# A change to a kernel

A Trainium2 kernel in raw Bass. Each change is traced through the code before it is run; then its result is given, and at the end why.

## The inputs

From the reference program:

~~~python
kernel_name = 'mk_flamingo_gated_d4_seqx_r8_2bd6b6'
~~~

The reference program's inputs, by name, type and shape:

~~~text
x: float32 [4, 512, 128]
ctx_1024: float32 [4, 77, 128]
mask_1x1xSxS2_ik0: int32 [1, 1, 512, 77]
g_xattn: float32 [4]
g_ffn: float32 [4]
L0_xattn_Wq: float32 [1024, 128]
L0_xattn_Wk: float32 [1024, 128]
L0_xattn_Wv: float32 [1024, 128]
L0_xattn_Wu: float32 [128, 1024]
L0_xattn_bu: float32 [128]
L0_xattn_qn_w: float32 [64]
L0_xattn_qn_b: float32 [64]
L0_xattn_kn_w: float32 [64]
L0_xattn_kn_b: float32 [64]
L0_ffn_W1: float32 [128, 512]
L0_ffn_b1: float32 [512]
L0_ffn_W2: float32 [512, 128]
L0_ffn_b2: float32 [128]
L1_xattn_gamma_media: float32 [128]
L1_xattn_beta_media: float32 [128]
L1_xattn_gamma_lat: float32 [128]
L1_xattn_beta_lat: float32 [128]
L1_xattn_Wq: float32 [128, 1024]
L1_xattn_bq: float32 [1024]
L1_xattn_Wkv: float32 [128, 2048]
L1_xattn_bkv: float32 [2048]
L1_xattn_Wo: float32 [1024, 128]
L1_xattn_bo: float32 [128]
L1_ffn_gate_w: float32 [128, 8]
L1_ffn_fc_w: float32 [8, 128, 512]
L1_ffn_proj_w: float32 [8, 512, 128]
L2_xattn_Wq: float32 [128, 128]
L2_xattn_Wkv: float32 [256, 128]
L2_xattn_Wo: float32 [128, 128]
L2_ffn_cn_w1: float32 [128, 128]
L2_ffn_cn_b1: float32 [128]
L2_ffn_cn_w2: float32 [128, 64]
L2_ffn_cn_b2: float32 [64]
L2_ffn_cn_w3: float32 [64, 32]
L2_ffn_cn_b3: float32 [32]
L2_ffn_cn_w4: float32 [32, 1]
L2_ffn_cn_b4: float32 [1]
L2_ffn_gc_w1: float32 [128, 64]
L2_ffn_gc_b1: float32 [64]
L2_ffn_gc_w2: float32 [64, 32]
L2_ffn_gc_b2: float32 [32]
L2_ffn_gc_w3: float32 [32, 1]
L2_ffn_gc_b3: float32 [1]
L2_ffn_adaptive_range: float32 [1]
L3_xattn_wq_w: float32 [128, 128]
L3_xattn_wq_b: float32 [128]
L3_xattn_wk_w: float32 [128, 128]
L3_xattn_wk_b: float32 [128]
L3_xattn_wv_w: float32 [128, 128]
L3_xattn_wv_b: float32 [128]
L3_xattn_wo_w: float32 [128, 128]
L3_xattn_wo_b: float32 [128]
L3_ffn_Wr: float32 [128, 8]
L3_ffn_br: float32 [8]
L3_ffn_W1: float32 [8, 128, 512]
L3_ffn_b1: float32 [8, 512]
L3_ffn_W2: float32 [8, 512, 128]
L3_ffn_b2: float32 [8, 128]
~~~

## The kernel

This version passes the check below. Parts that the changes do not touch are left out, as marked.

~~~python
from contextlib import ExitStack
import numpy as np
import concourse.bass as bass
from concourse import mybir
B, L, D = 4, 512, 128
# ... lines 6 to 11 stand in the diff
PC = 8
EPS = 1e-5
NEG = -1e9
ALU = mybir.AluOpType
ACT = mybir.ActivationFunctionType
# ... lines 17 to 23 stand in the diff
W_L2 = [("wq2", 128), ("wqr2", 128), ("wk2", 128), ("wkr2", 128), ("wv2", 128), ("wo2", 128),
        ("cw1", 128), ("cw2", 128), ("cw3", 128), ("cw4", 128), ("gw1", 64), ("gw2", 32), ("gw3", 128),
        ("twist", 128), ("cos", 512), ("sin", 512), ("block", 16), ("before", 64), ("gate1", 8)]
W_L3 = [("wq3", 128), ("wk3", 128), ("wv3", 128), ("wo3", 128), ("gate3", 8)]
# ... lines 28 to 35 stand in the diff
        out[name] = (at, n)
        at += n
    return out, at
class Signal:
    def __init__(self, sem, known, it, name, order=None, credit=0):
        self.sem, self.known, self.it, self.credit = sem, known.setdefault(name, {}), it, credit
# ... lines 42 to 44 left out
    def mark(self, *event):
        self.n += 1
        assert event not in self.seen
        self.seen[event] = self.n
        return self.sem, 1
    def at(self, *event):
        return self.value(self.order.get(event, 1) + self.credit)
    def value(self, n):
        it = self.it[0]
        return (self.sem, n if isinstance(it, int) else it * self.known.get("total", 0) + n)
# ... lines 55 to 62 left out
def schedule():
    big, turn, gen = Rotor(S0, S1), Rotor(T0, T1), Rotor(G0, G1)
    wide = Rotor(S0, S1, T0, T1)
    st = []
    def do(kind, *args):
        st.append((kind, args))
# ... lines 69 to 72 left out
        do("norm_apply", l, s)
    def norm_turn(l, s):
# ... lines 75 to 99 stand in the diff
        norm(l + 1, 1)
    def project(l, s):
        do("project", l, s, gen())
    for s in range(NS):
        norm(0, s)
# ... lines 105 to 112 stand in the diff
            slot = big()
            do("queries0", *tiles[n], slot)
# ... lines 115 to 120 left out
        before = slot
# ... lines 122 to 156 left out
    def moe(l, s):
# ... lines 158 to 160 left out
        for e in range(E + 1):
# ... lines 162 to 166 left out
            if e:
                do("expert_out", l, s, e - 1, gen())
    for s in range(NS):
        moe(3, s)
# ... lines 171 to 179 stand in the diff
    for c in range(3):
        twists = {}
# ... lines 182 to 186 left out
                    do("couple", s, c, twists[4, s])
    for s in range(NS):
# ... lines 189 to 196 stand in the diff
    return st
def program(nc, dram, known):
    steps = schedule()
    it = [0]
    signals = {}
    with ExitStack() as ctx:
        def sb(name, shape, dt=F32):
            return ctx.enter_context(nc.sbuf_tensor(name, shape, dt))
        def signal(name, order=None, credit=0):
            signals[name] = Signal(ctx.enter_context(nc.semaphore(name)), known, it, name, order, credit)
            return signals[name]
        W = {}
# ... lines 209 to 216 left out
        vcols, nv = columns(VECS)
        vec = sb("vec", [128, nv])
        rcols, nr = columns(ROWS)
        rows = sb("rows", [E, nr])
        def V(name, i=0, p=128):
            a = vcols[name][0] + i
            return vec[0:p, a:a + 1]
        def R(name, p=1):
            a, n = rcols[name]
            return rows[0:p, a:a + n]
        ident = W["ident"]
        ones = sb("ones", [1, 128])
# ... lines 229 to 231 left out
        moe = sb("moe", [128, 8192])
        centre = sb("centre", [128, 16])
        scaled = sb("scaled", [128, 16])
# ... lines 235 to 240 stand in the diff
        stat = sb("stat", [128, NS, NT, 6])
        mv = sb("mv", [128, NS, NT, 2])
# ... lines 243 to 245 left out
        mmv = sb("mmv", [KEYS, NS, 4])
        mn = sb("mn", [KEYS, NS, 128])
# ... lines 248 to 258 stand in the diff
        gt = sb("gt", [128, NS, 8, NT * E])
        gl = sb("gl", [128, NS, 8])
        psum = ctx.enter_context(nc.psum_tensor("psum", [128, 8 * 512], F32))
        qT0 = [a[:, 0:4096].rearrange("p (m q) -> p m q", m=8) for a in (arenaA, moe)]
        sq = arenaC[:, 0:1024]
# ... lines 264 to 280 stand in the diff
        unit_probs = [probs[:, i * 616:(i + 1) * 616] for i in range(4)]
        row_probs = [probs[:, i * 589:(i + 1) * 589] for i in range(8)]
        def slot(i, cols=None, p=128, at=0, p0=0):
            base = 1024 * i if i < 2 else 2048 + 512 * (i - 2)
            cols = cols if cols is not None else (1024 if i < 2 else 512)
            return psum[p0:p0 + p, base + at:base + at + cols]
        def scores_of(i):
            return slot(i).rearrange("p (r c) -> p r c", r=2)[:, :, 0:4 * KEYS]
# ... lines 289 to 294 stand in the diff
        loaded_ctx = signal("loaded_ctx")
        stored = signal("stored")
# ... lines 297 to 301 left out
        filled = [signal(f"filled_{i}") for i in range(6)]
        free = [signal(f"free_{i}", order=f"filled_{i}", credit=1) for i in range(6)]
# ... lines 304 to 313 left out
        exp_ready = signal("exp_ready")
        rsum_ready = signal("rsum_ready")
        probs_ready = signal("probs_ready")
# ... lines 317 to 324 stand in the diff
        heads_ready = signal("heads_ready")
        mean_ready = signal("mean_ready")
        coup_ready = signal("coup_ready")
        def tensor_did(*event):
            for i in range(6):
                if event in known[f"filled_{i}"]:
                    return filled[i].at(*event)
            return filled[0].at(*event)
        def reader_did(*event):
            for i in range(6):
                if event in known[f"filled_{i}"]:
                    return free[i].at(*event)
            return free[0].at(*event)
# ... lines 338 to 343 stand in the diff
        def _(sp):
            sp.dma_start(vec[:], dram["vec"]).then_inc(loaded_small.sem, 16)
            sp.dma_start(rows[:], dram["rows"]).then_inc(loaded_small.sem, 16)
            sp.dma_start(mask[:], dram["mask"]).then_inc(loaded_small.sem, 16)
            with sp.Fori(0, PAIRS) as pair:
                it[0] = pair
                sp.wait_ge(stored.sem, pair * (16 * NS) + 16)
                sp.dma_start(x[:].rearrange("p s t d -> p (s t d)"),
                             dram["x"][:, bass.ds(pair * (NS * L), NS * L)]).then_inc(loaded_x.sem, 16)
# ... lines 353 to 359 stand in the diff
                for s in range(NS):
                    sp.wait_ge(*reader_did("out", 7, s, E - 1))
# ... lines 362 to 364 left out
            sp.wait_ge(stored.sem, 16 * NS * PAIRS + 16)
        @block.tensor
        def _(pe):
            used = [0] * 6
            def take(i):
                used[i] += 1
                pe.wait_ge(*free[i].value(used[i]))
            def read(i, *event):
                if event not in known[f"filled_{i}"]:
                    pe.wait_ge(*reader_did(*event))
            def mm(out, lhsT, rhs, start=True, stop=True):
                return nc.tensor.matmul(out, lhsT, rhs, start=start, stop=stop)
            def tr(out, in_, p):
                return nc.tensor.transpose(out, in_, ident[0:p, 0:p])
            def norm_turn(l, s, i):
                pe.wait_ge(*xn_ready.at(l, s))
                take(i)
                for t in range(NT):
                    last = tr(slot(i, 128, at=128 * t), xn[:, s, t, :], 128)
                last.then_inc(*filled[i].mark("norm", l, s))
            def values0(s, h, i):
# ... lines 386 to 394 stand in the diff
                take(i)
                lhs, p, w = (ctxT[:, s * KEYS:(s + 1) * KEYS], KEYS, "wk0") if k == 4 else \
# ... lines 397 to 408 left out
            def scores(l, s, hf, t, i):
                if l == 0:
                    read(i, "tq", s, 3, 1)
                else:
                    pe.wait_ge(*(rotated.at(l, s) if l == 4 else reader_did("q", l, s)))
# ... lines 414 to 420 left out
                else:
                    for r in range(2):
                        h = 4 * (2 * hf + r)
                        last = mm(slot(i, 4 * KEYS, at=512 * r), rot[s][:, 0, t * 128:(t + 1) * 128],
# ... lines 425 to 458 stand in the diff
                    for m in range(n):
                        last = mm(out, oT[:, s if n == 1 else m, t * 128:(t + 1) * 128], W[w][:, m * 128:(m + 1) * 128],
# ... lines 461 to 464 left out
            def hidden(l, s, e, f, i):
# ... lines 466 to 468 left out
                elif e == 0 and f == 0:
                    pe.wait_ge(loaded_moe.sem, it[0] * 32 + (16 if l == 3 else 32))
# ... lines 471 to 473 left out
                mm(slot(i, L), W[w][:, c:c + 128], xnT[:, s, :]).then_inc(*filled[i].mark("hid", l, s, e, f))
# ... lines 475 to 486 left out
            def ffn_out(s, i):
                out_of(1, s, 0, i, "f0b", "b2_0")
            def expert_out(l, s, e, i):
# ... lines 490 to 528 left out
            def mix_values1(s, h, i):
# ... lines 530 to 537 left out
                last.then_inc(*filled[i].mark("pv1", s, h))
# ... lines 539 to 548 left out
            def gate_bias(s, i):
# ... lines 550 to 553 left out
                last.then_inc(*filled[i].mark("gT", s))
                read(i, "gT", s)
                take(i)
# ... lines 557 to 563 stand in the diff
                read(i, "norm", l, s)
                take(i)
# ... lines 566 to 578 stand in the diff
                mm(slot(i, 1, 64), W["gw1"], gl[:, s, 0:1]).then_inc(*filled[i].mark("g", s, 0))
                read(i, "g", s, 0)
                take(i)
                pe.sem_inc(held_pe.sem, 1)
                mm(slot(i, 1, 32), W["gw2"][0:64, :], gl[0:64, s, 1:2]).then_inc(*filled[i].mark("g", s, 1))
                read(i, "g", s, 1)
                take(i)
                mm(slot(i, 1), W["gw3"][0:32, :], gl[0:32, s, 2:3]).then_inc(*filled[i].mark("g", s, 2))
            def cycle(s, c, stage, i):
                src = xnT[:, s, :] if c == 0 else cur[:, s, :]
# ... lines 589 to 604 left out
            def cycle_out(s, i):
# ... lines 606 to 627 left out
        def _(act):
            def f(out, in_, func, **kw):
                return nc.scalar.activation(out, in_, func, **kw)
            def norm_turn(l, s, i):
                act.wait_ge(*filled[i].at("norm", l, s))
                if l == 2:
                    last = f(xnT[:, s, :], slot(i, L), ACT.Identity, scale=V("gl"), bias=V("bl"))
                else:
                    last = f(xnT[:, s, :], slot(i, L), ACT.Copy)
                last.then_inc(*free[i].mark("norm", l, s))
# ... lines 638 to 645 left out
            def turn_queries(s, k, n, h, i):
                p = KEYS if k == 4 else 128
                act.wait_ge(*filled[i].at("tq", s, k, h))
                src = slot(i).rearrange("p (m c) -> p m c", m=4)[:, :, 0:p] if k < 4 else \
                    slot(i)[:, :].rearrange("p (m c) -> p m c", m=4)[:, :, 0:KEYS]
                if k == 4:
                    act.wait_ge(*kbd0_clear.at(s))
                    for r in range(2):
                        half, a, b = slice(64 * r, 64 * r + 64), vcols["kw"][0], vcols["kb"][0]
                        last = f(kbd0[s][half, 4 * h:4 * h + 4, r, :], src[half, :, :], ACT.Identity,
                                 scale=vec[half, a:a + 1], bias=vec[half, b:b + 1])
                else:
# ... lines 658 to 681 stand in the diff
                      7: dict(func=ACT.Relu, bias=V("b1_3", 4 * e + fi))}[l]
# ... lines 683 to 688 left out
            def values1(s, c, h, i):
# ... lines 690 to 692 left out
                act.wait_ge(*filled[i].at("v1", s, c, h))
                f(v1[0:p, c, 512 * h:512 * h + 512], slot(i, 512, p), ACT.Copy).then_inc(*free[i].mark("v1", s, c, h))
            def media_keys1(s, h, i):
                act.wait_ge(*filled[i].at("km1", s, h))
                for m in range(4):
                    last = f(kmedia[:, 4 * h + m, :], slot(i, KEYS, at=KEYS * m), ACT.Identity,
                             bias=V("bk1", 4 * h + m))
# ... lines 700 to 747 left out
            f(gates_t[:, :], vec[:, a:a + 8], ACT.Tanh).then_inc(gates_tanh.sem, 1)
# ... lines 749 to 756 left out
        def _(pool):
# ... lines 758 to 760 left out
                    .then_inc(*rstd_ready.mark(l, s, again))
# ... lines 762 to 777 stand in the diff
                    .then_inc(*mrstd_ready.mark(s))
# ... lines 779 to 784 left out
            def normalise(l, s, hf, t, k):
                pool.wait_ge(*rsum_ready.at(l, s, hf, t))
                pr = unit_probs[k % 4].rearrange("p (h k) -> p h k", h=8)
# ... lines 788 to 794 stand in the diff
                it[0] = pair
# ... lines 796 to 800 left out
        def _(dve):
            auto = [0]
            def link(ins):
                auto[0] += 1
                ins.then_inc(*dve_step.mark("link", auto[0]))
                dve.wait_ge(*dve_step.at("link", auto[0]))
            v = nc.vector
            def norm_stats(l, s):
                if l == 0 and s == 0:
                    dve.wait_ge(loaded_x.sem, it[0] * 16 + 16)
# ... lines 811 to 813 left out
                dve.sem_inc(held_dve.sem, 1)
# ... lines 815 to 835 left out
            def media_norm(s):
                if s == 0:
                    dve.wait_ge(loaded_ctx.sem, it[0] * 32 + 32)
                link(v.bn_stats(mstat[:, s, :], ctx_rows[:, s, :]))
                dve.sem_inc(held_dve.sem, 1)
                link(v.bn_aggr(mmv[:, s, 0:2], mstat[:, s, :]))
                v.tensor_scalar(mmv[:, s, 2:3], mmv[:, s, 1:2], EPS, None, ALU.add).then_inc(*mvar_ready.mark(s))
                dve.wait_ge(*mrstd_ready.at(s))
                v.tensor_scalar(mn[:, s, :], ctx_rows[:, s, :], mmv[:, s, 0:1], mmv[:, s, 3:4],
# ... lines 845 to 852 stand in the diff
                link(v.tensor_reduce(hn[0:p, 0, :], sq[0:p, :].rearrange("p (h d) -> p h d", h=16), AX, ALU.add))
                v.tensor_scalar(hn[0:p, 1 + 2 * (TILES0.index((s, k)) % 2), :], hn[0:p, 0, :], 1.0 / DH0, EPS, ALU.mult, ALU.add)\
# ... lines 855 to 864 left out
            def less_max(l, s, hf, t, i, k):
                dve.wait_ge(*filled[i].at("sc", l, s, hf, t))
                sc = scores_of(i).rearrange("p r (j k) -> p r j k", j=4)
                if l == 6:
                    m = mask[:, t * KEYS:(t + 1) * KEYS]
                    dve.sem_inc(held_dve.sem, 1)
                    for r in range(2):
                        last = v.copy_predicated(
# ... lines 873 to 887 stand in the diff
                v.scalar_tensor_tensor(xs, slot(i, L), gates_t[:, l:l + 1], xs, ALU.mult, ALU.add)\
                    .then_inc(*free[i].mark(*label))
                dve.wait_ge(*free[i].at(*label))
            def project(l, s, i):
                add_to_x(l, s, i, ("proj", l, s))
            def ffn_out(s, i):
                add_to_x(1, s, i, ("out", 1, s, 0))
            def cycle_out(s, i):
                add_to_x(5, s, i, ("cyo", s))
            def expert_out(l, s, e, i):
# ... lines 898 to 904 left out
            def values1(s, c, h, i):
# ... lines 906 to 911 stand in the diff
                dve.wait_ge(*filled[i].at("k1", s, h))
                v.tensor_scalar(kh[:, h % 2, :], slot(i, L), V("bk1", h), None, ALU.add).then_inc(*free[i].mark("k1", s, h))
            def softmax1(s, h, t, i):
                k = 4 * (h % 2) + t
                dve.wait_ge(*filled[i].at("s1", s, h, t))
                v.tensor_reduce(nmax[:, t, 0:1], slot(i, 589), AX, ALU.max, negate=True).then_inc(*nmax_ready.mark(s, h, t))
                if t or h:
                    scale_row(s, *((h, t - 1) if t else (h - 1, 3)))
            def scale_row(s, h, t):
                k = 4 * (h % 2) + t
                dve.wait_ge(*reader_did("s1", s, h, t))
# ... lines 923 to 925 left out
            def turn_probs1(s, h, c, i):
# ... lines 927 to 931 left out
                v.tensor_copy(pT1[h % 2][:, c, :], slot(i, 512)).then_inc(*free[i].mark("tp1", s, h, c))
            def mix_values1(s, h, i):
                dve.wait_ge(*filled[i].at("pv1", s, h))
                v.tensor_scalar(oT[:, h, :], slot(i, L), V("bv1", h), None, ALU.add).then_inc(*free[i].mark("pv1", s, h))
            def logits(l, s, i):
# ... lines 937 to 940 left out
                v.tensor_tensor(gt[:, s, 0, :].rearrange("p (t e) -> p t e", t=NT), lg,
                                mx.unsqueeze(2).broadcast_to([128, NT, E]), ALU.add).then_inc(*free[i].mark("logits", l, s))
# ... lines 943 to 981 left out
            def gate_bias(s, i):
                dve.wait_ge(*filled[i].at("gT", s))
                v.tensor_copy(gT[:, :], slot(i, 512, E)).then_inc(*free[i].mark("gT", s))
                dve.wait_ge(*filled[i].at("gb", s))
# ... lines 986 to 1007 stand in the diff
                    dve.wait_ge(*filled[k].at("qr", l, s))
                    dve.wait_ge(*free[j].at("q", l, s))
                    dve.wait_ge(*heads_ready.at(l, s))
                    v.tensor_tensor(rt[:, 1, :], slot(k, L), W["sin"], ALU.mult).then_inc(*free[k].mark("qr", l, s))
                    dve.wait_ge(*free[k].at("qr", l, s))
                    v.tensor_tensor(rt[:, 0, :], rt[:, 0, :], rt[:, 1, :], ALU.add).then_inc(*rotated.mark(l, s))
# ... lines 1014 to 1019 stand in the diff
                v.tensor_scalar(gl[:, s, 0:1], gl[:, s, 4:5], 1.0 / L, None, ALU.mult).then_inc(*mean_ready.mark(s))
                dve.wait_ge(*reader_did("g", s, 2))
                link(v.tensor_scalar(gl[:, s, 5:6], gl[:, s, 3:4], scaled[:, 12:13], 0.1, ALU.mult, ALU.add))
            def couple(s, c, i):
                src = xnT[:, s, :] if c == 0 else cur[:, s, :]
                th = net[:, 4 * s + 3, :]
                dve.wait_ge(*reader_did("cy", s, c, 3))
                link(v.tensor_scalar(th, th, scaled[:, 13:14], gl[:, s, 5:6], ALU.mult, ALU.add))
                dve.wait_ge(*filled[i].at("cy", s, c, 4))
                v.tensor_tensor(th, slot(i, L), th, ALU.mult).then_inc(*free[i].mark("cy", s, c, 4))
                dve.wait_ge(*free[i].at("cy", s, c, 4))
# ... lines 1031 to 1037 stand in the diff
            for i in range(6):
                dve.sem_inc(free[i].sem, 1)
            dve.sem_inc(stored.sem, 16)
            v.memset(ones[:], 1.0).then_inc(consts_ready.sem, 1)
            v.memset(low[:], NEG).then_inc(consts_ready.sem, 1)
            v.memset(arenaB[:], 0.0).then_inc(consts_ready.sem, 1)
# ... lines 1044 to 1046 left out
            v.tensor_scalar(scaled[:, 0:2], vec[:, a:a + 2], 0.125, None, ALU.mult).then_inc(centred_small.sem, 1)
            a = vcols["bq1"][0]
            v.tensor_scalar(scaled[:, 2:10], vec[:, a:a + 8], float(128 ** -0.5), None, ALU.mult).then_inc(centred_small.sem, 1)
            v.tensor_scalar(scaled[:, 10:11], V("cb4"), 0.5, None, ALU.mult).then_inc(centred_small.sem, 1)
            v.tensor_scalar(scaled[:, 11:12], V("gb3"), 0.5, None, ALU.mult).then_inc(centred_small.sem, 1)
            v.tensor_scalar(scaled[:, 12:13], V("ar"), 0.7, None, ALU.mult).then_inc(centred_small.sem, 1)
            v.tensor_scalar(scaled[:, 13:14], V("ar"), 0.3, None, ALU.mult).then_inc(centred_small.sem, 1)
            dve.wait_ge(centred_small.sem, 6)
            dve.sem_inc(consts_ready.sem, 1)
            need(dve, "wq0")
            for n, w in enumerate(("wk0", "wq0")):
                w3 = W[w].rearrange("p (h d) -> p h d", h=16)
                v.tensor_reduce(centre[:], w3, AX, ALU.add).then_inc(centring.sem, 1)
                dve.wait_ge(centring.sem, 3 * n + 1)
                v.tensor_scalar(centre[:], centre[:], -1.0 / DH0, None, ALU.mult).then_inc(centring.sem, 1)
# ... lines 1062 to 1065 left out
                dve.sem_inc(centred.sem, 1)
# ... lines 1067 to 1079 left out
def kernel(**inputs):
# ... lines 1081 to 1103 left out
    twist[96 + q, 32 + q] = -1
    twist[q, 64 + q] = -1
# ... lines 1106 to 1113 stand in the diff
        "wo1": rows_by_tile(a["L1_xattn_Wo"]),
        "gate1": a["L1_ffn_gate_w"],
# ... lines 1116 to 1124 left out
    def col(v):
        v = v.reshape(-1)
        return padded(v[:, None]) if v.size < 128 else v.reshape(-1, 128).T
    def same(v):
        return _np.tile(v.reshape(1, -1), (128, 1))
    gates = _np.stack([a["g_xattn"], a["g_ffn"]], 1).reshape(-1)
    vecs = {
        "qw": col(_np.tile(a["L0_xattn_qn_w"], 2)), "qb": col(_np.tile(a["L0_xattn_qn_b"], 2)),
        "kw": col(_np.tile(a["L0_xattn_kn_w"], 2)), "kb": col(_np.tile(a["L0_xattn_kn_b"], 2)),
        "b1_0": col(a["L0_ffn_b1"]), "gm": col(a["L1_xattn_gamma_media"]), "bm": col(a["L1_xattn_beta_media"]),
        "gl": col(a["L1_xattn_gamma_lat"]), "bl": col(a["L1_xattn_beta_lat"]), "bq1": col(a["L1_xattn_bq"]),
        "bk1": col(a["L1_xattn_bkv"][:1024]), "bv1": col(a["L1_xattn_bkv"][1024:]),
# ... lines 1137 to 1149 stand in the diff
    arrays = {
        "x": a["x"].reshape(B * NT, 128, D).transpose(1, 0, 2).reshape(128, -1),
# ... lines 1152 to 1171 left out
~~~

## The check

Each version is built for the chip and then run in the instruction-level simulator with its race detector on. The run must end, and the outputs must be finite and agree with the reference within bounds. A version can fail by a data race, a semaphore race, a deadlock, NaN or inf, wrong values, a read of memory that it has not written, or a refusal by the build. The simulator fills memory that was never written with NaN and refuses most reads of bytes that still belong to an earlier tile.

## Change 1, to the kernel above

~~~diff
--- before.py
+++ after.py
@@ -6,6 +6,8 @@
 PAIRS, NS = 2, 2
 NT = L // 128
 KEYS = 77
+CHUNKS = 5
+ROWS8 = 8 * KEYS
 H0, DH0 = 16, 64
 H1 = 8
 E, FT = 8, 4
@@ -17,7 +19,7 @@
 F32 = mybir.dt.float32
 I32 = mybir.dt.int32
 AX = mybir.AxisListType.X
-W_FIRST = [("ident", 128), ("wk0", 1024), ("wq0", 1024)]
+W_FIRST = [("ident", 128), ("own_head", 40), ("wk0", 1024), ("wq0", 1024)]
 W_REST0 = [("wv0", 1024), ("wu0", 1024), ("f0a", 512), ("f0b", 512)]
 W_L1 = [("wq1", 1024), ("wk1", 1024), ("wv1", 1024), ("wo1", 1024)]
 W_MOE = [("fc", 4096), ("pj", 4096)]
@@ -28,8 +30,8 @@
 W_GROUPS = [("first", W_FIRST), ("rest0", W_REST0), ("l1", W_L1), ("l2", W_L2), ("l3", W_L3)]
 VECS = [("qw", 1), ("qb", 1), ("kw", 1), ("kb", 1), ("b1_0", 4), ("gm", 1), ("bm", 1), ("gl", 1), ("bl", 1),
         ("bq1", 8), ("bk1", 8), ("bv1", 8), ("cb1", 1), ("cb2", 1), ("cb3", 1), ("cb4", 1), ("gb1", 1),
-        ("gb2", 1), ("gb3", 1), ("ar", 1), ("qb3", 1), ("kb3", 1), ("vb3", 1), ("b1_3", 32), ("g", 8)]
-ROWS = [("bu", 128), ("b2_0", 128), ("bo1", 128), ("bo3", 128), ("b2_3", 128), ("br3", 8)]
+        ("gb2", 1), ("gb3", 1), ("ar", 1), ("qb3", 1), ("kb3", 1), ("b1_3", 32), ("g", 8)]
+ROWS = [("bu", 128), ("b2_0", 128), ("bo1", 128), ("bo3", 128), ("vb3", 128), ("b2_3", 128), ("br3", 8)]
 def columns(parts):
     at, out = 0, {}
     for name, n in parts:
@@ -75,25 +77,23 @@
         do("norm_turn", l, s, gen())
     def small_attention(l, before={}):
         units = [(s, hf, t) for s in range(NS) for hf in range(2) for t in range(NT)]
-        n, mixes = len(units), 4 if l == 0 else 1
-        for k in range(n + 6):
+        n = len(units)
+        for k in range(n + 5):
             for step in before.get(k, ()):
                 step()
             if k < n:
                 slot = big()
                 do("scores", l, *units[k], slot)
                 do("less_max", l, *units[k], slot, k)
-                do("exp", l, *units[k], k)
-            if 1 <= k < n + 1:
+                do("exp", l, *units[k], slot, k)
+            if l == 0 and 1 <= k < n + 1:
                 do("normalise", l, *units[k - 1], k - 1)
-            if k >= 7 and k % 4 == 3:
-                s, hf, _ = units[k - 7]
-                for j in range(mixes):
-                    do("mix_values", l, s, hf, j, gen())
             if k in (12, 20):
                 project(l, 0 if k == 12 else 1)
             if k == 13:
                 norm(l + 1, 0)
+            if 4 <= k < n + 4:
+                do("mix_values", l, *units[k - 4], k - 4, gen())
             if 3 <= k < n + 3:
                 for r in range(2):
                     do("turn_probs", l, *units[k - 3], k - 3, r, turn())
@@ -105,8 +105,9 @@
     for s in range(NS):
         norm_turn(0, s)
         do("clear_keys0", s)
+        do("repeat_context", s)
         for h in range(2):
-            do("values0", s, h, gen())
+            do("values0", s, h, big())
     tiles = TILES0
     for n in range(len(tiles) + 2):
         if n < len(tiles):
@@ -171,9 +172,9 @@
         norm(4, s)
     norm_turn(4, 0)
     for s in range(NS):
-        do("clear_values", s)
-    do("project_heads", 4, 0, gen(), big(), big())
-    small_attention(4, {2: (lambda: norm_turn(4, 1),), 3: (lambda: do("project_heads", 4, 1, gen(), gen(), turn()),)})
+        do("sum_columns", s)
+    do("project_heads", 4, 0, gen(), turn(), turn(), big())
+    small_attention(4, {2: (lambda: norm_turn(4, 1),), 3: (lambda: do("project_heads", 4, 1, gen(), gen(), turn(), big()),)})
     for s in range(NS):
         norm_turn(5, s)
         do("global_net", s, gen())
@@ -189,8 +190,8 @@
         do("cycle_out", s, gen())
         norm(6, s)
     norm_turn(6, 0)
-    do("project_heads", 6, 0, gen(), big(), big())
-    small_attention(6, {2: (lambda: norm_turn(6, 1),), 3: (lambda: do("project_heads", 6, 1, gen(), gen(), turn()),)})
+    do("project_heads", 6, 0, gen(), turn(), turn(), big())
+    small_attention(6, {2: (lambda: norm_turn(6, 1),), 3: (lambda: do("project_heads", 6, 1, gen(), gen(), turn(), big()),)})
     for s in range(NS):
         moe(7, s)
         do("store", s)
@@ -235,6 +236,7 @@
         gates_t = sb("gates_t", [128, 8])
         x = sb("x", [128, NS, NT, 128])
         ctxT = sb("ctxT", [128, NS * KEYS])
+        ctx_again = sb("ctx_again", [128, NS, 128 * CHUNKS])
         ctx_rows = sb("ctx_rows", [KEYS, NS, 128])
         xn = sb("xn", [128, NS, NT, 128])
         xnT = sb("xnT", [128, NS, L])
@@ -248,11 +250,12 @@
         mnT = sb("mnT", [128, NS, KEYS])
         hn = sb("hn", [128, 5, 16])
         arenaA = sb("arenaA", [128, 5120])
-        arenaB = sb("arenaB", [128, 2, 8 * L])
+        arenaB = sb("arenaB", [128, 10 * L])
         arenaC = sb("arenaC", [128, 8 * L])
         probs = sb("probs", [128, 8 * 616])
         nmax = sb("nmax", [128, 4, 8])
         rsum = sb("rsum", [128, 4, 2, 8])
+        recip = sb("recip", [128, 2, 128])
         qh = sb("qh", [128, 2, L])
         kh = sb("kh", [128, 2, L])
         kmedia = sb("kmedia", [128, H1, KEYS])
@@ -264,17 +267,20 @@
         qn = arenaC[:, 1024:3072].rearrange("p (i n) -> p i n", i=2)
         rot, cur = [qh, kh], kh
         W["fc"], W["pj"] = moe[:, 0:4096], moe[:, 4096:8192]
-        v0 = [a[:, 4096:5120] for a in (arenaA, moe)]
-        kbd0_flat = [probs[:, 2464:2464 + 16 * KEYS], moe[:, 5120:5120 + 16 * KEYS]]
+        own_head = W["own_head"].rearrange("p (c h) -> p c h", h=8)
+        own_pair = [W["own_head"].rearrange("p (m n) -> p m n", n=10)[:, :, 8 * d:8 * d + 2] for d in range(2)]
+        v0 = [a.rearrange("p (g m d r c) -> p g m d r c", g=2, m=4, d=2, r=2)
+              for a in (arenaB[:, 5 * L:9 * L], moe[:, 5376:5376 + 4 * L])]
+        kbd0_flat = [probs[:, 2464:2464 + 16 * KEYS], moe[:, 4096:4096 + 16 * KEYS]]
         kbd0 = [a.rearrange("p (m r k) -> p m r k", m=8, r=2) for a in kbd0_flat]
         kbd = [arenaA[:, 1280 * s:1280 * s + 16 * KEYS].rearrange("p (h k) -> p h k", h=16) for s in range(NS)]
-        vpad_flat = [arenaA[:, 2560 + 512 * s:3072 + 512 * s] for s in range(NS)]
-        vpad = [a.rearrange("p (h c) -> p h c", h=16) for a in vpad_flat]
-        cmp = arenaB[:, 0, 0:3 * NT * E * E].rearrange("p (n c) -> p n c", n=3)
-        gT = arenaB[0:E, 1, 0:L]
+        vsum = [arenaA[:, 2560 + 1280 * s:3840 + 1280 * s].rearrange("p (c g n) -> p c g n", c=CHUNKS, g=2)
+                for s in range(NS)]
+        cmp = arenaB[:, 0:3 * NT * E * E].rearrange("p (n c) -> p n c", n=3)
+        gT = arenaB[0:E, 5 * L:6 * L]
         v1 = arenaA[:, :].rearrange("p (c n) -> p c n", c=5)
-        pT = [arenaB[:, i, :].rearrange("p (r j q) -> p r j q", r=2, j=4) for i in range(2)]
-        pT1 = [arenaB[:, i, 0:5 * L].rearrange("p (c q) -> p c q", c=5) for i in range(2)]
+        pT = [arenaB[:, i * 640:(i + 1) * 640].rearrange("p (c q) -> p c q", c=CHUNKS) for i in range(4)]
+        pT1 = [arenaB[:, 5 * L * i:5 * L * (i + 1)].rearrange("p (c q) -> p c q", c=5) for i in range(2)]
         oT = arenaC[:, :].rearrange("p (m q) -> p m q", m=8)
         hid = arenaC[:, :].rearrange("p (i f q) -> p i f q", i=2, f=FT)
         net = arenaC[:, :].rearrange("p (i q) -> p i q", i=8)
@@ -289,6 +295,7 @@
         loaded = {g: signal("loaded_" + g) for g, _ in W_GROUPS}
         held_dve = signal("held_dve")
         held_pe = signal("held_pe")
+        held_pool = signal("held_pool")
         loaded_moe = signal("loaded_moe")
         loaded_small = signal("loaded_small")
         loaded_x = signal("loaded_x")
@@ -317,8 +324,9 @@
         probs1_ready = signal("probs1_ready")
         nmax_ready = signal("nmax_ready")
         kbd0_clear = signal("kbd0_clear")
-        vpad_clear = signal("vpad_clear")
-        keys_ready = signal("keys_ready")
+        sums_set = signal("sums_set")
+        context_set = signal("context_set")
+        unit_max = signal("unit_max")
         gate_exp = signal("gate_exp")
         gate_ready = signal("gate_ready")
         rotated = signal("rotated")
@@ -338,6 +346,8 @@
         def need(eng, *names):
             for g in sorted({group_of[n] for n in names}):
                 eng.wait_ge(loaded[g].sem, 16)
+        def by_head(l, k):
+            return k % 2 == 1 if l == 6 else k % 4 == 2
         NSMALL = 3
         block = ctx.enter_context(nc.Block())
         @block.sync
@@ -353,7 +363,7 @@
                 sp.dma_start(ctxT[:], dram["ctxT"][:, bass.ds(pair * (NS * KEYS), NS * KEYS)]).then_inc(loaded_ctx.sem, 16)
                 sp.dma_start(ctx_rows[:].rearrange("p s d -> p (s d)"),
                              dram["ctx"][:, bass.ds(pair * (NS * 128), NS * 128)]).then_inc(loaded_ctx.sem, 16)
-                sp.wait_ge(*tensor_did("pv", 0, 1, 1, 3))
+                sp.wait_ge(*tensor_did("pv", 0, 1, 1, NT - 1))
                 sp.dma_start(moe[:], dram["w_moe1"]).then_inc(loaded_moe.sem, 16)
                 sp.wait_ge(*reader_did("out", 3, 1, E - 1))
                 sp.dma_start(moe[:], dram["w_moe3"]).then_inc(loaded_moe.sem, 16)
@@ -386,9 +396,13 @@
                 if s == 0 and h == 0:
                     pe.wait_ge(loaded_ctx.sem, it[0] * 32 + 32)
                     need(pe, "wv0")
-                take(i)
-                mm(slot(i, 512, KEYS), ctxT[:, s * KEYS:(s + 1) * KEYS], W["wv0"][:, h * 512:(h + 1) * 512])\
-                    .then_inc(*filled[i].mark("v0", s, h))
+                pe.wait_ge(*context_set.at(s))
+                take(i)
+                for m in range(4):
+                    for d in range(2):
+                        last = mm(slot(i, 128, at=128 * (2 * m + d)), ctx_again[:, s, 128 * (m + d):128 * (m + d + 1)],
+                                  W["wv0"][:, 128 * (4 * h + m):128 * (4 * h + m + 1)])
+                last.then_inc(*filled[i].mark("v0", s, h))
             def queries0(s, k, i):
                 pe.wait_ge(centred.sem, 2)
                 read(i, "norm", 0, s)
@@ -425,34 +439,35 @@
                                   kbd[s][:, h:h + 4, :].rearrange("p j k -> p (j k)"))
                 last.then_inc(*filled[i].mark("sc", l, s, hf, t))
             def turn_probs(l, s, hf, t, k, r, i):
-                pe.wait_ge(*probs_ready.at(l, s, hf, t))
-                take(i)
-                for j in range(4):
-                    c = 308 * r + KEYS * j
-                    last = tr(slot(i, 128, KEYS, 128 * j), unit_probs[k % 4][:, c:c + KEYS], 128)
+                if l and by_head(l, k):
+                    read(i, "sc", l, s, hf, t)
+                else:
+                    pe.wait_ge(*(probs_ready if l == 0 else exp_ready).at(l, s, hf, t))
+                take(i)
+                for c in (range(4), (4,))[r]:
+                    p = min(128, ROWS8 - 128 * c)
+                    last = tr(slot(i, 128, p, 128 * (c % 4)), unit_probs[k % 4][:, 128 * c:128 * c + p], 128)
                 last.then_inc(*filled[i].mark("tp", l, s, hf, t, r))
-            def mix_values(l, s, hf, j, i):
-                read(i, "tp", l, s, hf, 3, 1)
+            def mix_values(l, s, hf, t, k, i):
+                read(i, "tp", l, s, hf, t, 1)
                 if l == 0:
                     read(i, "v0", s, 1)
                     take(i)
-                    for r in range(2):
-                        h = 2 * (4 * hf + j) + r
-                        last = mm(slot(i, L, 64, p0=64 * r), v0[s][:, 64 * h:64 * h + 64],
-                                  pT[hf][:, j // 2, 2 * (j % 2) + r, :])
+                    for m in range(4):
+                        for d in range(2):
+                            last = mm(slot(i, 128, at=128 * m), v0[s][:, hf, m, d, :, :].rearrange("p r c -> p (r c)"),
+                                      pT[k % 4][:, m + d, :], start=d == 0, stop=d == 1)
                 else:
-                    read(i, "kv", l, s)
+                    read(i, "val", l, s)
+                    pe.wait_ge(*sums_set.at(s))
                     take(i)
-                    for jj in range(4):
-                        for r in range(2):
-                            g = 2 * hf + r
-                            last = mm(slot(i, L, 32, p0=32 * g), vpad[s][:, 4 * g + jj, :], pT[hf][:, r, jj, :],
-                                      start=jj == 0, stop=jj == 3)
-                last.then_inc(*filled[i].mark("pv", l, s, hf, j))
+                    for c in range(CHUNKS):
+                        last = mm(slot(i, 128), vsum[s][:, c, hf, :], pT[k % 4][:, c, :], start=c == 0, stop=c == CHUNKS - 1)
+                last.then_inc(*filled[i].mark("pv", l, s, hf, t))
             def project(l, s, i):
                 w, n, bias = {0: ("wu0", 8, "bu"), 2: ("wo1", 8, "bo1"), 4: ("wo2", 1, None), 6: ("wo3", 1, "bo3")}[l]
                 need(pe, w)
-                read(i, *(("pv1", s, H1 - 1) if l == 2 else ("pv", l, s, 1, 3 if l == 0 else 0)))
+                read(i, *(("pv1", s, H1 - 1) if l == 2 else ("pv", l, s, 1, NT - 1)))
                 take(i)
                 for t in range(NT):
                     out = slot(i, 128, at=128 * t)
@@ -557,7 +572,7 @@
                 for t in range(NT):
                     last = mm(slot(i, 128, at=128 * t), gT[:, t * 128:(t + 1) * 128], R("b2_3", E))
                 last.then_inc(*filled[i].mark("gb", s))
-            def project_heads(l, s, i, j, k):
+            def project_heads(l, s, i, j, k, n):
                 wq, wqr, wk, wkr, wv = ("wq2", "wqr2", "wk2", "wkr2", "wv2") if l == 4 else ("wq3", None, "wk3", None, "wv3")
                 need(pe, wq)
                 cT = ctxT[:, s * KEYS:(s + 1) * KEYS]
@@ -566,13 +581,18 @@
                 last = mm(slot(i, KEYS), W[wk], cT)
                 if l == 4:
                     last = mm(slot(i, KEYS, at=KEYS), W[wkr], cT)
-                last = mm(slot(i, 128, KEYS, at=256), cT, W[wv])
                 last.then_inc(*filled[i].mark("kv", l, s))
                 take(j)
                 mm(slot(j, L), W[wq], xnT[:, s, :]).then_inc(*filled[j].mark("q", l, s))
                 if l == 4:
                     take(k)
                     mm(slot(k, L), W[wqr], xnT[:, s, :]).then_inc(*filled[k].mark("qr", l, s))
+                take(n)
+                for c in range(CHUNKS):
+                    last = mm(slot(n, 128, at=128 * c), ctx_again[:, s, 128 * c:128 * (c + 1)], W[wv], stop=l == 4)
+                    if l == 6:
+                        last = mm(slot(n, 128, at=128 * c), ones[:, :], R("vb3"), start=False)
+                last.then_inc(*filled[n].mark("val", l, s))
             def global_net(s, i):
                 pe.wait_ge(*mean_ready.at(s))
                 take(i)
@@ -658,24 +678,28 @@
                     last = f(qT0[s][:, 4 * h:4 * h + 4, k * 128:(k + 1) * 128], src, ACT.Identity,
                              scale=scaled[:, 0:1], bias=scaled[:, 1:2])
                 last.then_inc(*free[i].mark("tq", s, k, h))
-            def exp(l, s, hf, t, k):
+            def exp(l, s, hf, t, i, k):
+                if by_head(l, k):
+                    act.wait_ge(*unit_max.at(l, s, hf, t))
+                    for h in range(8):
+                        last = f(unit_probs[k % 4][:, KEYS * h:KEYS * (h + 1)], slot(i, KEYS, at=512 * (h // 4) + KEYS * (h % 4)),
+                                 ACT.Exp, bias=nmax[:, k % 4, h:h + 1],
+                                 **(dict(accum_out=rsum[:, k % 4, 0, h:h + 1]) if l == 0 else {}))
+                    last.then_inc(*free[i].mark("sc", l, s, hf, t))
+                    return
                 act.wait_ge(*reader_did("sc", l, s, hf, t))
                 f(unit_probs[k % 4], unit_probs[k % 4], ACT.Exp).then_inc(*exp_ready.mark(l, s, hf, t))
             def turn_probs(l, s, hf, t, k, r, i):
                 act.wait_ge(*filled[i].at("tp", l, s, hf, t, r))
-                f(pT[hf][0:KEYS, r, :, t * 128:(t + 1) * 128], slot(i, 512, KEYS).rearrange("p (j q) -> p j q", j=4),
-                  ACT.Copy).then_inc(*free[i].mark("tp", l, s, hf, t, r))
-            def mix_values(l, s, hf, j, i):
-                act.wait_ge(*filled[i].at("pv", l, s, hf, j))
-                if l == 0:
-                    last = f(oT[:, 4 * hf + j, :], slot(i, L), ACT.Copy)
-                elif l == 4:
-                    last = f(oT[64 * hf:64 * hf + 64, s, :], slot(i, L, 64, p0=64 * hf), ACT.Copy)
-                else:
-                    a = vcols["vb3"][0]
-                    last = f(oT[64 * hf:64 * hf + 64, s, :], slot(i, L, 64, p0=64 * hf), ACT.Identity,
-                             bias=vec[64 * hf:64 * hf + 64, a:a + 1])
-                last.then_inc(*free[i].mark("pv", l, s, hf, j))
+                out, src = (pT[k % 4][:, 0:4, :].rearrange("p c q -> p (c q)"), slot(i)) if r == 0 else \
+                    (pT[k % 4][0:ROWS8 - 512, 4, :], slot(i, 128, ROWS8 - 512))
+                f(out, src, ACT.Copy).then_inc(*free[i].mark("tp", l, s, hf, t, r))
+            def mix_values(l, s, hf, t, k, i):
+                if l:
+                    return
+                act.wait_ge(*filled[i].at("pv", l, s, hf, t))
+                f(oT[:, 4 * hf:4 * hf + 4, t * 128:(t + 1) * 128], slot(i).rearrange("p (m q) -> p m q", m=4), ACT.Copy)\
+                    .then_inc(*free[i].mark("pv", l, s, hf, t))
             def hidden(l, s, e, fi, i):
                 act.wait_ge(*filled[i].at("hid", l, s, e, fi))
                 kw = {1: dict(func=ACT.Relu, bias=V("b1_0", fi)), 3: dict(func=ACT.Gelu),
@@ -762,16 +786,29 @@
             def norm_again(l, s):
                 norm_stats(l, s, True)
             def clear_keys0(s):
-                nc.gpsimd.memset(kbd0_flat[s], 0.0)
-                nc.gpsimd.memset(v0[s], 0.0).then_inc(*kbd0_clear.mark(s))
-            def project_heads(l, s, i, j, k):
+                if s == 0:
+                    nc.gpsimd.memset(v1[:, 4, :], 0.0)
+                nc.gpsimd.memset(kbd0_flat[s], 0.0).then_inc(*kbd0_clear.mark(s))
+            def project_heads(l, s, i, j, k, n):
                 need(pool, "block")
-                pool.wait_ge(*keys_ready.at(l, s))
+                pool.wait_ge(*reader_did("kv", l, s))
                 nc.gpsimd.tensor_tensor(kbd[s], rot[s][:, 1, 0:KEYS].unsqueeze(1).broadcast_to([128, 16, KEYS]),
                                         W["block"].unsqueeze(2).broadcast_to([128, 16, KEYS]), ALU.mult)\
                     .then_inc(*heads_ready.mark(l, s))
-            def clear_values(s):
-                nc.gpsimd.memset(vpad_flat[s], 0.0).then_inc(*vpad_clear.mark(s))
+            def sum_columns(s):
+                for g in range(2):
+                    last = nc.gpsimd.tensor_copy(
+                        vsum[s][:, :, g, 64 - 64 * g:128 - 64 * g].rearrange("p c (h d) -> p c h d", h=8),
+                        own_head.unsqueeze(3).broadcast_to([128, CHUNKS, 8, 8]))
+                last.then_inc(*sums_set.mark(s))
+            def repeat_context(s):
+                if s == 0:
+                    pool.wait_ge(loaded_ctx.sem, it[0] * 32 + 32)
+                    pool.sem_inc(held_pool.sem, 1)
+                c = ctxT[:, s * KEYS:(s + 1) * KEYS]
+                nc.gpsimd.tensor_copy(ctx_again[:, s, 0:ROWS8].rearrange("p (h k) -> p h k", h=8),
+                                      c.unsqueeze(1).broadcast_to([128, 8, KEYS]))
+                nc.gpsimd.tensor_copy(ctx_again[:, s, ROWS8:], c[:, 0:128 * CHUNKS - ROWS8]).then_inc(*context_set.mark(s))
             def media_norm(s):
                 pool.wait_ge(*mvar_ready.at(s))
                 nc.gpsimd.tensor_tensor(mmv[:, s, 3:4], mmv[:, s, 2:3], half_power[0:KEYS, 0:1], ALU.pow)\
@@ -788,7 +825,8 @@
                 nc.gpsimd.tensor_tensor(pr, pr, rsum[:, k % 4, 1, :].unsqueeze(2).broadcast_to([128, 8, KEYS]), ALU.mult)\
                     .then_inc(*probs_ready.mark(l, s, hf, t))
             parts = dict(norm_stats=norm_stats, norm_again=norm_again, media_norm=media_norm, head_norm=head_norm,
-                         normalise=normalise, clear_keys0=clear_keys0, clear_values=clear_values, project_heads=project_heads)
+                         normalise=normalise, clear_keys0=clear_keys0, sum_columns=sum_columns, project_heads=project_heads,
+                         repeat_context=repeat_context)
             pool.memset(half_power[:], -0.5).then_inc(consts_ready.sem, 1)
             pool.wait_ge(consts_ready.sem, 6)
             with pool.Fori(0, PAIRS) as pair:
@@ -845,8 +883,11 @@
                                 ALU.subtract, ALU.mult).then_inc(*mn_ready.mark(s))
             def values0(s, h, i):
                 dve.wait_ge(*filled[i].at("v0", s, h))
-                dve.wait_ge(*kbd0_clear.at(s))
-                v.tensor_copy(v0[s][0:KEYS, 512 * h:512 * h + 512], slot(i, 512, KEYS)).then_inc(*free[i].mark("v0", s, h))
+                src = slot(i).rearrange("p (m d r c) -> p m d r c", m=4, d=2, r=2)
+                for d in range(2):
+                    last = v.tensor_tensor(v0[s][:, h, :, d, :, :], src[:, :, d, :, :],
+                                           own_pair[d].unsqueeze(3).broadcast_to([128, 4, 2, DH0]), ALU.mult)
+                last.then_inc(*free[i].mark("v0", s, h))
             def head_norm(s, k, i):
                 p = KEYS if k == 4 else 128
                 dve.wait_ge(*squares.at(s, k))
@@ -873,15 +914,28 @@
                             sc[:, r, :, :], m.unsqueeze(1).broadcast_to([128, 4, KEYS]),
                             low[:, 0:1].unsqueeze(2).broadcast_to([128, 4, KEYS]))
                     link(last)
-                link(v.tensor_reduce(nmax[:, k % 4, :], sc, AX, ALU.max, negate=True))
-                nm = nmax[:, k % 4, :].rearrange("p (r j) -> p r j", r=2).unsqueeze(3).broadcast_to([128, 2, 4, KEYS])
-                v.tensor_tensor(unit_probs[k % 4].rearrange("p (r j k) -> p r j k", r=2, j=4), sc, nm, ALU.add)\
-                    .then_inc(*free[i].mark("sc", l, s, hf, t))
+                v.tensor_reduce(nmax[:, k % 4, :], sc, AX, ALU.max, negate=True).then_inc(*unit_max.mark(l, s, hf, t))
+                if not by_head(l, k):
+                    dve.wait_ge(*unit_max.at(l, s, hf, t))
+                    nm = nmax[:, k % 4, :].rearrange("p (r j) -> p r j", r=2).unsqueeze(3).broadcast_to([128, 2, 4, KEYS])
+                    v.tensor_tensor(unit_probs[k % 4].rearrange("p (r j k) -> p r j k", r=2, j=4), sc, nm, ALU.add)\
+                        .then_inc(*free[i].mark("sc", l, s, hf, t))
             def normalise(l, s, hf, t, k):
-                dve.wait_ge(*exp_ready.at(l, s, hf, t))
-                link(v.tensor_reduce(rsum[:, k % 4, 0, :], unit_probs[k % 4].rearrange("p (h k) -> p h k", h=8),
-                                     AX, ALU.add))
+                if by_head(l, k):
+                    dve.wait_ge(*reader_did("sc", l, s, hf, t))
+                else:
+                    dve.wait_ge(*exp_ready.at(l, s, hf, t))
+                    link(v.tensor_reduce(rsum[:, k % 4, 0, :], unit_probs[k % 4].rearrange("p (h k) -> p h k", h=8),
+                                         AX, ALU.add))
                 v.reciprocal(rsum[:, k % 4, 1, :], rsum[:, k % 4, 0, :]).then_inc(*rsum_ready.mark(l, s, hf, t))
+            def mix_values(l, s, hf, t, k, i):
+                if l == 0:
+                    return
+                a, b = 64 * hf, 64 - 64 * hf
+                dve.wait_ge(*filled[i].at("pv", l, s, hf, t))
+                link(v.reciprocal(recip[a:a + 64, k % 2, :], slot(i, 128, 64, p0=b)))
+                v.tensor_tensor(oT[a:a + 64, s, t * 128:(t + 1) * 128], slot(i, 128, 64, p0=a), recip[a:a + 64, k % 2, :],
+                                ALU.mult).then_inc(*free[i].mark("pv", l, s, hf, t))
             def add_to_x(l, s, i, label):
                 dve.wait_ge(*filled[i].at(*label))
                 xs = x[:, s, :, :].rearrange("p t d -> p (t d)")
@@ -906,6 +960,8 @@
                 if h == 0:
                     return
                 p = KEYS if c == 4 else 128
+                if c == 4:
+                    dve.wait_ge(*kbd0_clear.at(0))
                 dve.wait_ge(*filled[i].at("v1", s, c, h))
                 v.tensor_copy(v1[0:p, c, 512 * h:512 * h + 512], slot(i, 512, p)).then_inc(*free[i].mark("v1", s, c, h))
             def keys1(s, h, i):
@@ -986,22 +1042,16 @@
                 xs = x[:, s, :, :].rearrange("p t d -> p (t d)")
                 v.tensor_tensor(xs, slot(i, L), xs, ALU.add).then_inc(*free[i].mark("gb", s))
                 dve.wait_ge(*free[i].at("gb", s))
-            def project_heads(l, s, i, j, k):
+            def project_heads(l, s, i, j, k, n):
                 dve.wait_ge(*filled[i].at("kv", l, s))
                 rt = rot[s]
                 kk = rt[:, 1, 0:KEYS]
                 if l == 4:
                     v.tensor_tensor(kk, slot(i, KEYS), W["cos"][:, 0:KEYS], ALU.mult)
                     link(v.tensor_tensor(rt[:, 1, 128:128 + KEYS], slot(i, KEYS, at=KEYS), W["sin"][:, 0:KEYS], ALU.mult))
-                    v.tensor_tensor(kk, kk, rt[:, 1, 128:128 + KEYS], ALU.add).then_inc(*keys_ready.mark(l, s))
+                    v.tensor_tensor(kk, kk, rt[:, 1, 128:128 + KEYS], ALU.add).then_inc(*free[i].mark("kv", l, s))
                 else:
-                    v.tensor_scalar(kk, slot(i, KEYS), V("kb3"), None, ALU.add).then_inc(*keys_ready.mark(l, s))
-                if l == 4:
-                    dve.wait_ge(*vpad_clear.at(s))
-                for a in range(4):
-                    last = v.tensor_copy(vpad[s][0:KEYS, :, :].rearrange("p (g j) c -> p g j c", g=4)[:, :, a, 8 * a:8 * a + 8],
-                                         slot(i, 128, KEYS, at=256).rearrange("p (g c) -> p g c", g=4)[:, :, 8 * a:8 * a + 8])
-                last.then_inc(*free[i].mark("kv", l, s))
+                    v.tensor_scalar(kk, slot(i, KEYS), V("kb3"), None, ALU.add).then_inc(*free[i].mark("kv", l, s))
                 dve.wait_ge(*filled[j].at("q", l, s))
                 if l == 4:
                     v.tensor_tensor(rt[:, 0, :], slot(j, L), W["cos"], ALU.mult).then_inc(*free[j].mark("q", l, s))
@@ -1014,6 +1064,14 @@
                 else:
                     v.tensor_scalar(rt[:, 0, :], slot(j, L), V("qb3"), float(8 ** -0.5), ALU.add, ALU.mult)\
                         .then_inc(*free[j].mark("q", l, s))
+                dve.wait_ge(*filled[n].at("val", l, s))
+                for g in range(2):
+                    last = v.tensor_tensor(
+                        vsum[s][:, :, g, 64 * g:64 * g + 64].rearrange("p c (h d) -> p c h d", h=8),
+                        slot(n, 640).rearrange("p (c n) -> p c n", c=CHUNKS)[:, :, 64 * g:64 * g + 64]
+                        .rearrange("p c (h d) -> p c h d", h=8),
+                        own_head.unsqueeze(3).broadcast_to([128, CHUNKS, 8, 8]), ALU.mult)
+                last.then_inc(*free[n].mark("val", l, s))
             def global_net(s, i):
                 dve.wait_ge(*reader_did("norm", 5, s))
                 link(v.tensor_reduce(gl[:, s, 4:5], xnT[:, s, :], AX, ALU.add))
@@ -1031,7 +1089,7 @@
                 v.tensor_tensor(cur[:, s, :], src, th, ALU.add).then_inc(*coup_ready.mark(s, c))
             parts = dict(norm_stats=norm_stats, norm_again=norm_again, norm_apply=norm_apply, media_norm=media_norm,
                          values0=values0, head_norm=head_norm, head_scale=head_scale, less_max=less_max, normalise=normalise,
-                         project=project, ffn_out=ffn_out, cycle_out=cycle_out, expert_out=expert_out,
+                         mix_values=mix_values, project=project, ffn_out=ffn_out, cycle_out=cycle_out, expert_out=expert_out,
                          values1=values1, keys1=keys1, softmax1=softmax1, turn_probs1=turn_probs1,
                          mix_values1=mix_values1, logits=logits, gates=gates, gate_bias=gate_bias,
                          project_heads=project_heads, global_net=global_net, couple=couple)
@@ -1106,8 +1164,10 @@
     twist[32 + q, 96 + q] = 1
     before = _np.broadcast_to((_np.arange(8)[None, :] < _np.arange(8)[:, None]).astype(_np.float32).reshape(1, 64), (128, 64))
     block = (heads[:, None] // 8 == _np.arange(16)[None, :]).astype(_np.float32)
+    row = _np.arange(128)[:, None, None] + 128 * _np.arange(5)[None, :, None]
+    own_head = (row // 77 == _np.arange(8)[None, None, :]).astype(_np.float32).reshape(128, 40)
     w = {
-        "ident": _np.eye(128, dtype=_np.float32),
+        "ident": _np.eye(128, dtype=_np.float32), "own_head": own_head,
         "wq0": a["L0_xattn_Wq"].T, "wk0": a["L0_xattn_Wk"].T, "wv0": a["L0_xattn_Wv"].T,
         "wu0": rows_by_tile(a["L0_xattn_Wu"].T), "f0a": a["L0_ffn_W1"], "f0b": rows_by_tile(a["L0_ffn_W2"]),
         "wq1": a["L1_xattn_Wq"], "wk1": a["L1_xattn_Wkv"][:, :1024], "wv1": a["L1_xattn_Wkv"][:, 1024:],
@@ -1137,13 +1197,13 @@
         "cb1": col(a["L2_ffn_cn_b1"]), "cb2": col(a["L2_ffn_cn_b2"]), "cb3": col(a["L2_ffn_cn_b3"]),
         "cb4": same(a["L2_ffn_cn_b4"]), "gb1": col(a["L2_ffn_gc_b1"]), "gb2": col(a["L2_ffn_gc_b2"]),
         "gb3": same(a["L2_ffn_gc_b3"]), "ar": same(a["L2_ffn_adaptive_range"]),
-        "qb3": col(a["L3_xattn_wq_b"]), "kb3": col(a["L3_xattn_wk_b"]), "vb3": col(a["L3_xattn_wv_b"]),
+        "qb3": col(a["L3_xattn_wq_b"]), "kb3": col(a["L3_xattn_wk_b"]),
         "b1_3": col(a["L3_ffn_b1"]), "g": same(gates),
     }
     rws = _np.zeros((E, sum(n for _, n in ROWS)), _np.float32)
     at = columns(ROWS)[0]
     for name, v in (("bu", a["L0_xattn_bu"]), ("b2_0", a["L0_ffn_b2"]), ("bo1", a["L1_xattn_bo"]),
-                    ("bo3", a["L3_xattn_wo_b"]), ("br3", a["L3_ffn_br"])):
+                    ("bo3", a["L3_xattn_wo_b"]), ("vb3", a["L3_xattn_wv_b"]), ("br3", a["L3_ffn_br"])):
         rws[0, at[name][0]:at[name][0] + at[name][1]] = v
     rws[:, at["b2_3"][0]:at["b2_3"][0] + 128] = a["L3_ffn_b2"]
     mask = a["mask_1x1xSxS2_ik0"].reshape(NT, 128, KEYS).transpose(1, 0, 2).reshape(128, NT * KEYS)
~~~

### Trace

1. Hunks in order.
- Constants: CHUNKS=5, ROWS8=616. `own_head` (40 columns) joins group "first". vb3 moves from VECS to ROWS.
- Schedule: `mix_values` runs once per unit, at trip u+4. `exp` gets the slot. values0 uses big slots. project_heads gets a fourth slot `n`.
- SBUF: ctx_again and recip are new, arenaB shrinks to 5120 columns, and v0, kbd0, vsum, pT, pT1 and gT get new views.
- Signals: held_pool, sums_set, context_set and unit_max are added; vpad_clear and keys_ready go.
- SP waits on pv(0,1,1,3) before w_moe1.
- PE: values0, turn_probs, mix_values and project_heads change.
- ACT: `exp` is per head on some units, and the copies change.
- Pool: v1 chunk 4 memset, sum_columns, repeat_context.
- DVE: values0, less_max, normalise, mix_values, project_heads, and a values1 wait.
- Host: own_head and vb3.

2. Space. arenaB falls from 32768 to 20480 bytes per partition. Added are ctx_again 5120, recip 1024 and own_head 160, so the total falls.

3. Views. pT[3] ends at column 2560 = 5L. v0[0] is 2560:4608, with 2·4·2·2·64 = 2048 elements. In moe, qT0[1] is 0:4096, kbd0 is 4096:5328 and v0[1] is 5376:7424, all disjoint. vsum[0] is arenaA 2560:3840 and vsum[1] is 3840:5120. kbd[1] ends at 2512.

4. Layer 0 indexing. Is `own_pair` the right mask? Flat index 10m+8d+r must equal 8(m+d)+(2m+r), and it does. Heads 2m and 2m+1 occupy rows 154m..154m+153: m=0 is 0..153 in chunks 0,1; m=2 is 308..461 in chunks 2,3; m=3 is 462..615 in chunks 3,4. Output partition 64r+c of oT tile 4hf+m is head 2(4hf+m)+r, as in the removed code.

5. Rows 104..127 of chunk 4 in pT are never copied. Is NaN possible? `v.memset(arenaB[:], 0.0)` sets them first; later contents come from pT1 and cmp, finite as far as printed. On the other operand, row 616 and above gives 616//77 = 8, which matches no head, so v0 and vsum hold zero there. ctx_again columns 616:640 are filled by the second copy of 24 columns, so no unwritten operand enters the product.

6. values0. The eight 128-column outputs fill 1024 columns, four to a bank, each group a single matmul. PE waits `context_set.at(s)`. The mark is on the second Pool copy only; each Q7 core handles its instructions in sequence and completion joins all eight, so the first copy is covered. Both DVE operations read one PSUM and one SBUF input with three free dimensions. `need(dve, "wq0")` precedes and covers own_head.

7. exp by head. Does ACT collide with DVE on the score banks? DVE reads with `tensor_reduce(...)...unit_max.mark`, then nothing more on such a unit; ACT waits `unit_max.at`. On other units ACT waits for the free mark. For l=6 the predicated copies are linked before the reduction. The slot's free count has exactly one mark per unit, from ACT or from DVE.

8. Reuse of unit_probs[k%4]. ACT writes unit 6 over unit 2. ACT has executed turn_probs of unit 2 at trip 5, waiting on both `filled` tp events, before exp 6. A DVE write for unit 4 waits for scores 4, issued on PE behind the transposes of unit 0; matmuls complete in program order. In layer 0, Pool's normalise precedes through probs_ready.

9. Reuse of nmax. DVE writes unit 6's entry while ACT may read unit 2's? In layer 0, scores 6 takes the slot last freed by unit 4, which took it after unit 2 was freed by ACT. In layer 4 the extra big() at trip 3 shifts parity: unit 3 then takes unit 2's slot, and unit 6 is behind it on PE. Either way the bias reads are over. In layer 6, by the same chain, unit 1's slot is taken by project_heads at trip 3, before unit 5.

10. rsum. In layer 0 ACT's accumulators write entry 2; DVE's reciprocal for k-4 stands before less_max k, whose unit_max ACT awaits. normalise waits the free mark on these units, so the RAW edge is present. Entry 1 is rewritten only after scores k, behind PE's probs_ready wait for k-4.

11. Transposes. r=0 writes four 128×128 outputs in one bank; r=1 writes 104 partitions. For l≠0, by-head units wait on the sc reader, others on exp_ready, and exp_ready is marked exactly there. mix_values waits tp r=1; r=0's copy is earlier on ACT's FIFO. pT[k%4] is overwritten by unit u+4 at trip u+7, after PE's mix u at trip u+4, and ACT waits the later filled tp.

12. Layers 4 and 6. vsum for g puts values at 64g..64g+63 and own_head repeated eight times in the other half. The product gives numerators at a=64hf and sums at b=64−64hf, with head h at offset 8h+d in both. Starts are 0 or 64 with 64 partitions. The reciprocal reads partitions b and writes a; the Trainium skill describes different start quadrants of input and output as a case that is held, not refused. The link orders its result before the multiply, whose inputs are one PSUM and one SBUF. Scores are max-subtracted, so each sum is at least 1.

13. The vb3 bias: `ones` by R("vb3") adds to each row with start=False right after its own chunk's start. The next chunk's start clears bits, not data, per the PSUM page of the Trainium skill, and chunk 3 is complete before chunk 4 opens the second bank. Normalising afterwards yields value plus bias. Layer 4 needs none.

14. v1 chunk 4. Its rows 77 and up formerly were zeroed by the v0 memset; now `memset(v1[:, 4, :], 0.0)` does it each pair, after vsum[1] used those bytes. DVE waits `kbd0_clear.at(0)`; ACT waited for it in turn_queries with k=4.

15. Removed waits. keys_ready is replaced by the kv free mark on the same final key instruction. vpad_clear is replaced by sums_set at PE; DVE and Pool write disjoint columns.

16. Trips. n+5 = 21 trips: unit 7 mixes at 11 before project at 12; unit 15 at 19 before project at 20. oT rewritten by unit 8 in layer 0 follows PE's project of s=0. SP's moe load waits for unit 15's matmul, the last read of v0[1].

17. Deadlock. At trip 3 PE takes S for val after unit 1 is freed; DVE reached units 0..2 first. DVE's mix u at trip u+4 needs only ACT work from trip u+3. No cycle appears.

18. Pair 2. ctx_again and v0 are overwritten only after layer-0 norms that wait on x loaded after both stores. Pool waits loaded_ctx at it·32+32.

19. No fault was found. The riskiest new access is ACT reading nmax and score banks beside DVE, closed by `act.wait_ge(*unit_max.at(l, s, hf, t))` and the slot chain; residual risk lies in left-out lines. The forecast is a pass.

Verdict before the run: it passes the check (chance of passing: 83 in 100).

### Result

The version passed the check.

## Why change 1 passed

A near version read memory that it had not written, or went out of bounds:

~~~text
RuntimeError: Attempt to read data for sbuf tensor arenaA (id: 36) accessed memory that's partially uninitialized
~~~

From that version to this one:

~~~diff
--- before.py
+++ after.py
@@ -272,5 +272,5 @@
         v0 = [a.rearrange("p (g m d r c) -> p g m d r c", g=2, m=4, d=2, r=2)
               for a in (arenaB[:, 5 * L:9 * L], moe[:, 5376:5376 + 4 * L])]
-        kbd0_flat = [probs[:, 2464:2464 + 16 * KEYS], moe[:, 5120:5120 + 16 * KEYS]]
+        kbd0_flat = [probs[:, 2464:2464 + 16 * KEYS], moe[:, 4096:4096 + 16 * KEYS]]
         kbd0 = [a.rearrange("p (m r k) -> p m r k", m=8, r=2) for a in kbd0_flat]
         kbd = [arenaA[:, 1280 * s:1280 * s + 16 * KEYS].rearrange("p (h k) -> p h k", h=16) for s in range(NS)]
@@ -296,4 +296,5 @@
         held_dve = signal("held_dve")
         held_pe = signal("held_pe")
+        held_pool = signal("held_pool")
         loaded_moe = signal("loaded_moe")
         loaded_small = signal("loaded_small")
@@ -786,4 +787,6 @@
                 norm_stats(l, s, True)
             def clear_keys0(s):
+                if s == 0:
+                    nc.gpsimd.memset(v1[:, 4, :], 0.0)
                 nc.gpsimd.memset(kbd0_flat[s], 0.0).then_inc(*kbd0_clear.mark(s))
             def project_heads(l, s, i, j, k, n):
@@ -802,4 +805,5 @@
                 if s == 0:
                     pool.wait_ge(loaded_ctx.sem, it[0] * 32 + 32)
+                    pool.sem_inc(held_pool.sem, 1)
                 c = ctxT[:, s * KEYS:(s + 1) * KEYS]
                 nc.gpsimd.tensor_copy(ctx_again[:, s, 0:ROWS8].rearrange("p (h k) -> p h k", h=8),
@@ -957,4 +961,6 @@
                     return
                 p = KEYS if c == 4 else 128
+                if c == 4:
+                    dve.wait_ge(*kbd0_clear.at(0))
                 dve.wait_ge(*filled[i].at("v1", s, c, h))
                 v.tensor_copy(v1[0:p, c, 512 * h:512 * h + 512], slot(i, 512, p)).then_inc(*free[i].mark("v1", s, c, h))
~~~

The place most open to breaking is chunk 4 of `v1`, a view of `arenaA`. Each batch item has 77 context rows, so the layer-2 copies fill only `v1[0:p, c, ...]` with `p = KEYS if c == 4 else 128`. Rows 77 to 127 of columns 4096 to 5119 need another writer. Before the change that was `nc.gpsimd.memset(v0[s], 0.0)`, because `v0[0]` was `arenaA` 4096:5120. The change moves `v0[0]` into `arenaB` and drops that memset. `vsum[1]` also covers these bytes, but is first written by `sum_columns`, after layer 2.

The near version had no replacement, and its run stopped with "sbuf tensor arenaA ... partially uninitialized". The message names no instruction; likely it is the layer-2 mixing matmul reading all 128 rows of chunk 4, whose body is left out.

This version adds `nc.gpsimd.memset(v1[:, 4, :], 0.0)`. The next Pool memset marks `kbd0_clear`. DVE now has `dve.wait_ge(*kbd0_clear.at(0))` before its chunk 4 copy, and ACT had already waited in `turn_queries` with k = 4, so neither copy can be overwritten by the zeros.

The deciding rule, that bytes must be written before they are read, comes from the check and the message. On a chip, stale bytes there could reach the product as NaN; not run.

The trace in hindsight. The forecast was right. Step 14 decided it: it names the lost v0 memset, its replacement and both waits. Step 12 is false where it says "different start quadrants of input and output as a case that is held". The Vector page compares an input's start with the last read from the same memory, and an output's start with the last output into it; it never compares input with output. The reciprocal reads PSUM at b and writes SBUF at a, and the pass settles that the build accepts it. The recounts in steps 3, 4, 5, 11 and 16 hold. Step 2's list of additions is incomplete: moving `vb3` into ROWS widens `rows` by 128 columns, 512 bytes per partition, and narrows `vec` by 4 bytes; its conclusion that the total falls still holds. Step 5 rested partly on unprinted writers of `arenaB` ("as far as printed"); the pass closes that for the simulator.

To carry over. When a buffer moves out of a shared arena and its memset goes with it, list every other view of the old bytes and find who now writes the padding rows before their first read.
